# GNN residual layer-norm kernel: per-strip degree chain moved from VectorE to GpSimd, with finer hand-over of the U blocks between ACT, DVE, GpSimd and PE

A Trainium2 kernel in raw Bass, reviewed for correctness before it was run.

## The reference

~~~python
import numpy as np
import jax
import jax.numpy as jnp
def _softmax(x, axis=-1):
    return jax.nn.softmax(x, axis=axis)
def _gelu(x):
    return jax.nn.gelu(x, approximate=True)
def _silu(x):
    return jax.nn.silu(x)
def _sigmoid(x):
    return jax.nn.sigmoid(x)
def _layernorm(x, axis=-1, eps=1e-05):
    m = jnp.mean(x, axis=axis, keepdims=True)
    v = jnp.var(x, axis=axis, keepdims=True)
    return (x - m) / jnp.sqrt(v + eps)
def _scatter_add(tgt, idx, src, axis=0):
    return tgt.at[idx].add(src)
def _segment_sum(src, seg, n):
    return jax.ops.segment_sum(src, seg, n)
kernel_name = 'mk_adj_resnorm_d1_adj_r2_472f15'
def setup_inputs(seed: int=0):
    np.random.seed(seed)
    _w = jnp.asarray
    def _rec_inputs():
        import jax
        import jax.numpy as jnp
        _gk = jax.random.key(seed)
        x = 7.22e-05 + 1 * jax.random.normal(jax.random.fold_in(_gk, 1), (2048, 512), jnp.float32)
        _a = jax.random.bernoulli(jax.random.fold_in(_gk, 2), 0.000976562, (2048, 2048))
        _a = jnp.logical_or(_a, jnp.swapaxes(_a, -1, -2))
        _a = jnp.logical_or(_a, jnp.eye(2048, dtype=bool))
        _af = _a.astype(jnp.float32)
        _d = jnp.maximum(_af.sum(-1), 1.0) ** (-0.5)
        _af = _af * _d[..., :, None] * _d[..., None, :]
        adj = _af
        return (x, adj)
    x, adj = _rec_inputs()
    def _L0_gnn_setup():
        import jax, jax.numpy as jnp
        import numpy as np
        N = 4096
        D = 512
        def adjacent_mat(adj):
            adj = adj + jnp.eye(adj.shape[0], dtype=adj.dtype)
            deg = jnp.sum(adj, axis=1)
            dinv = jnp.where(deg > 0, deg ** (-0.5), 0.0).astype(adj.dtype)
            return dinv[:, None] * adj * dinv[None, :]
        key = jax.random.key(seed)
        k1, k2 = jax.random.split(key)
        x = jax.random.normal(k1, (N, D), dtype=jnp.float32)
        Coefficient2 = 1e-08 * jnp.ones((N, N), dtype=jnp.float32)
        A = jax.random.uniform(k2, (N, N), dtype=jnp.float32)
        return {'x': x, 'Coefficient2': Coefficient2, 'A': A}
    _L0_gnn_all = _L0_gnn_setup()
    _L0_gnn_in = {k: v for k, v in _L0_gnn_all.items() if k in ()}
    del _L0_gnn_all
    return {'x': x, 'adj': adj}
def reference(x, adj):
    import jax
    import jax.numpy as jnp
    def _L0_gnn_ref(x, Coefficient2, A):
        import jax, jax.numpy as jnp
        import numpy as np
        N = 4096
        D = 512
        def adjacent_mat(adj):
            adj = adj + jnp.eye(adj.shape[0], dtype=adj.dtype)
            deg = jnp.sum(adj, axis=1)
            dinv = jnp.where(deg > 0, deg ** (-0.5), 0.0).astype(adj.dtype)
            return dinv[:, None] * adj * dinv[None, :]
        A_c = jax.lax.stop_gradient(A)
        adj = adjacent_mat((A_c + A_c.T) * 0.5)
        y = Coefficient2 @ adj
        y = y @ x
        return y
    x = _layernorm(x + _L0_gnn_ref(x, adj, adj), axis=-1)
    return x
_drawn_inputs = setup_inputs
def setup_inputs(seed=0):
    import zlib
    import numpy as np
    out = dict(_drawn_inputs(seed))
    spreads = {}
    factors = {}
    for name, (base, spread) in spreads.items():
        noise = np.random.default_rng([zlib.crc32(name.encode()), seed]).standard_normal(out[name].shape)
        drawn = base * np.exp(spread * noise) if base else spread * noise
        out[name] = jnp.asarray(drawn.astype(out[name].dtype))
    for name, factor in factors.items():
        out[name] = (out[name] * factor).astype(out[name].dtype)
    return out
~~~

## The kernel before

This version passed the check below.

~~~python
from contextlib import ExitStack
import concourse.bass as bass
from concourse import mybir
P = 128
F32 = mybir.dt.float32
F32R = mybir.dt.float32r
ALU = mybir.AluOpType
ACT = mybir.ActivationFunctionType
LN_EPS = 1e-5
DEG_MIN = 1e-34
RING_R = 4
BATCH = 4
PIECES = 4
def gnn_resnorm_kernel(nc: bass.Bass, x: bass.AP, adj: bass.AP, out: bass.AP):
    N, D = x.shape
    NB = N // P
    GROUPS = [range(0, 6), range(6, 11), range(11, 16)]
    assert N == 2048 and D == 512 and GROUPS[-1][-1] == NB - 1
    GW = len(GROUPS[0]) * P
    G1 = len(GROUPS[1])
    UX_STEP = NB - len(GROUPS[0])
    HALF = NB // 2
    def batches(j):
        rows = [("row", c, min(BATCH, NB - c)) for c in range(j, NB, BATCH)]
        cols = [("col", r, min(BATCH, NB - r)) for r in range(j + 1, NB, BATCH)]
        return rows + cols
    BATCHES = [batches(j) for j in range(NB)]
    BATCH_BASE = [sum(len(b) for b in BATCHES[:j]) for j in range(NB + 1)]
    AHEAD = 4
    STRIPS = [[2], [3], [4, 5]] + [[j + 3] if j + 3 < NB else [] for j in range(3, NB)]
    def between_products(j):
        return [(i, n) for i in STRIPS[j] for n in range(len(BATCHES[i]))] if j >= 0 else []
    with ExitStack() as ctx:
        top = [(nc.sbuf_base + 31) // 32 * 32]
        def at(name, shape, dt, offset):
            return nc.alloc_sbuf_tensor_at(name, [P, *shape], dt, offset=offset)
        def sb(name, shape, dt):
            size = 4
            for n in shape:
                size *= n
            top[0] += (size + 31) // 32 * 32
            return at(name, shape, dt, top[0] - (size + 31) // 32 * 32)
        AT = sb("AT", [NB, N], F32)
        uh_at = top[0]
        UH = sb("UH", [NB, D], F32R)
        ul_at = top[0]
        UL = sb("UL", [NB, D], F32R)
        strip_row = at("strip_row", [RING_R, N], F32, uh_at)
        ux = at("ux", [NB, D], F32, ul_at)
        strip_col = at("strip_col", [2, NB - 1, P], F32, ul_at + 8 * D * 4)
        slots_at = top[0]
        SLOT = 2 * D + 2 * GW
        sb("slots", [2, SLOT], F32)
        def in_slot(name, shape, dt, skip):
            return [at(f"{name}{i}", shape, dt, slots_at + (i * SLOT + skip) * 4) for i in range(2)]
        ZH = in_slot("ZH", [D], F32R, 0)
        ZL = in_slot("ZL", [D], F32R, D)
        MH = in_slot("MH", [GW], F32R, 2 * D)
        ML = in_slot("ML", [GW], F32R, 2 * D + GW)
        ATH = in_slot("ATH", [HALF, P], F32R, 0)
        ATL = in_slot("ATL", [HALF, P], F32R, HALF * P)
        xr = sb("xr", [2, D], F32)
        outr = sb("outr", [2, D], F32)
        natural = [at("natural0", [G1 * P], F32, top[0] - 2 * D * 4),
                   at("natural1", [G1 * P], F32, uh_at + 13 * D * 4)]
        ident = sb("ident", [P], F32)
        rowsum = sb("rowsum", [NB], F32)
        deg = sb("deg", [NB], F32)
        degc = sb("degc", [NB], F32)
        mask = sb("mask", [NB], F32)
        root = sb("root", [NB], F32)
        inv = sb("inv", [NB], F32)
        corr = sb("corr", [NB], F32)
        corr2 = sb("corr2", [NB], F32)
        dinv = sb("dinv", [NB], F32)
        dinv_half = sb("dinv_half", [NB], F32)
        dinv_sq = sb("dinv_sq", [NB], F32)
        stats = sb("stats", [2, 6], F32)
        meanvar = sb("meanvar", [2, 2], F32)
        ln = sb("ln", [2, 8], F32)
        banks = [ctx.enter_context(nc.psum_tensor(f"bank{i}", [P, 512], F32)) for i in range(8)]
        def acc(m):
            return banks[m % 8]
        TB = banks[6:8]
        def sem(name):
            return ctx.enter_context(nc.semaphore(name))
        piece_in = [sem(f"piece_in{i}") for i in range(PIECES)]
        row_in = [sem(f"row_in{i}") for i in range(RING_R)]
        col_in = [sem(f"col_in{i}") for i in range(2)]
        nat_in = [sem(f"nat_in{i}") for i in range(2)]
        x_in = [sem(f"x_in{i}") for i in range(2)]
        ux_in = [sem(f"ux_in{i}") for i in range(3)]
        out_done = [sem(f"out_done{i}") for i in range(2)]
        ident_ready = sem("ident_ready")
        tr_done = sem("tr_done")
        tr_copied = sem("tr_copied")
        msum_done = sem("msum_done")
        deg_chain = sem("deg_chain")
        degc_ready = sem("degc_ready")
        root_done = sem("root_done")
        dinv_ready = sem("dinv_ready")
        mh_done = sem("mh_done")
        ml_done = sem("ml_done")
        zh_done = sem("zh_done")
        zl_done = sem("zl_done")
        prod_done = sem("prod_done")
        ex_done = sem("ex_done")
        u_done = sem("u_done")
        uh_done = sem("uh_done")
        ul_done = sem("ul_done")
        ath_done = sem("ath_done")
        atl_done = sem("atl_done")
        half_done = sem("half_done")
        y_read = sem("y_read")
        ln_chain = sem("ln_chain")
        var_ready = sem("var_ready")
        lroot_done = sem("lroot_done")
        o_ready = sem("o_ready")
        LAST1 = 3 * NB
        def row_nth(j):
            return 16 * (j // RING_R + (j % RING_R > 0))
        def nth(s, slot):
            return 8 * s + (16 - 8 * slot)
        WIDTHS = [len(g) for g in GROUPS]
        PAIRS = [NB * sum(WIDTHS[:g]) for g in range(4)]
        def through(g, k):
            return PAIRS[g] + WIDTHS[g] * (k + 1)
        def complete(g, m):
            return through(g, NB - 2) + m - GROUPS[g][0] + 1
        def block(ap, k):
            return ap[bass.ts(k, P), :]
        ctx_block = ctx.enter_context(nc.Block())
        @ctx_block.sync
        def _(sp):
            def load_x(k, s, slot):
                sp.dma_start(xr[:, slot, :], block(x, k)).then_inc(x_in[slot], 16)
            def load_ux(g, blocks):
                for m in blocks:
                    sp.dma_start(ux[:, m, :], block(x, m)).then_inc(ux_in[g], 16)
            def load_rows(j):
                if j >= RING_R:
                    sp.wait_ge(ml_done, j - RING_R + 1)
                if j == 0:
                    for n in range(PIECES):
                        cols = slice(n * N // PIECES, (n + 1) * N // PIECES)
                        sp.dma_start(strip_row[:, 0, cols], block(adj, 0)[:, cols]).then_inc(piece_in[n], 16)
                else:
                    sp.dma_start(strip_row[:, j % RING_R, :], block(adj, j)).then_inc(row_in[j % RING_R], 16)
            def load_cols(j):
                if j >= 2:
                    sp.wait_ge(tr_copied, BATCH_BASE[j - 1])
                sp.dma_start(strip_col[:, j % 2, 0:NB - 1 - j, :],
                             adj[(j + 1) * P:N, j * P:(j + 1) * P].rearrange("(r p) c -> p r c", p=P)
                             ).then_inc(col_in[j % 2], 16)
            for j in range(RING_R):
                load_rows(j)
                load_cols(j)
                if j < 2:
                    load_x(j, j, j)
            for j in range(2, NB):
                if j + 2 < NB:
                    load_rows(j + 2)
                sp.wait_ge(zl_done, j - 1)
                load_x(j, j, j % 2)
                if j + 2 < NB - 1:
                    load_cols(j + 2)
                if j == UX_STEP - 2:
                    load_ux(0, GROUPS[0])
            def load_step(g, k, s, slot):
                sp.wait_ge(ml_done, s - 1)
                m0 = GROUPS[g][0]
                sp.dma_start(natural[slot][:, :], block(adj, k)[:, m0 * P:(m0 + G1) * P]
                             ).then_inc(nat_in[slot], 16)
                sp.wait_ge(zl_done, s - 1)
                load_x(k, s, slot)
            for g in (1, 2):
                load_step(g, 0, g * NB, 0)
                load_step(g, 1, g * NB + 1, 1)
                sp.wait_ge(tr_copied, BATCH_BASE[NB])
                load_ux(g, GROUPS[g])
                with sp.Fori(1, NB // 2) as i:
                    for slot in range(2):
                        load_step(g, 2 * i + slot, 2 * i + (g * NB + slot), slot)
            sp.wait_ge(zl_done, LAST1 - 1)
            load_x(0, 0, 0)
            sp.wait_ge(zl_done, LAST1)
            load_x(1, 0, 1)
            def store(m, slot):
                sp.wait_ge(o_ready, m + 1)
                sp.dma_start(block(out, m), outr[:, slot, :]).then_inc(out_done[slot], 16)
            with sp.Fori(0, NB // 2 - 1) as i:
                for slot in range(2):
                    store(2 * i + slot, slot)
                    load_x(2 * i + (2 + slot), 0, slot)
            for slot in range(2):
                store(NB - 2 + slot, slot)
            for slot in range(2):
                sp.wait_ge(out_done[slot], 16 * (NB // 2))
        @ctx_block.gpsimd
        def _(pool):
            nc.gpsimd.memset(ident[:, :], 0.0).then_inc(ident_ready, 1)
            pool.wait_ge(ident_ready, 1)
            nc.gpsimd.affine_select(out=ident[:, :], in_=ident[:, :], compare_op=ALU.not_equal, fill=1.0,
                                    base=0, pattern=[[-1, P]], channel_multiplier=1).then_inc(ident_ready, 1)
            with pool.Fori(0, NB) as m:
                pool.wait_ge(uh_done, m + 1)
                one = bass.ds(m, 1)
                nc.gpsimd.tensor_tensor(UL[:, one, :], ux[:, one, :], UH[:, one, :].bitcast(F32), ALU.subtract
                                        ).then_inc(ul_done, 1)
        @ctx_block.scalar
        def _(act):
            def copy_batch(j, n):
                kind, first, count = BATCHES[j][n]
                b = BATCH_BASE[j] + n
                act.wait_ge(tr_done, b + 1)
                src = TB[b % 2][:, 0:count * P]
                if kind == "col":
                    dst = AT[:, j, first * P:(first + count) * P]
                else:
                    dst = AT[:, first:first + count, j * P:(j + 1) * P]
                    src = src.rearrange("p (n c) -> p n c", n=count)
                nc.scalar.activation(dst, src, ACT.Copy).then_inc(tr_copied, 1)
            def z_high(k, s, slot):
                act.wait_ge(x_in[slot], nth(s, slot))
                nc.scalar.activation(ZH[slot][:, :], xr[:, slot, :], ACT.Copy, scale=dinv[:, bass.ds(k, 1)]
                                     ).then_inc(zh_done, 1)
            def ex_scale(m):
                nc.scalar.activation(ux[:, m, :], ux[:, m, :], ACT.Copy, scale=dinv_sq[:, m:m + 1]
                                     ).then_inc(ex_done, 1)
            def u_high(blocks):
                for m in blocks:
                    act.wait_ge(u_done, m + 1)
                    nc.scalar.activation(UH[:, m, :], ux[:, m, :], ACT.Copy).then_inc(uh_done, 1)
            def degree_root(j):
                act.wait_ge(degc_ready, j + 1)
                nc.scalar.activation(root[:, j:j + 1], degc[:, j:j + 1], ACT.Sqrt).then_inc(root_done, 1)
            for j in range(2):
                for n in range(len(BATCHES[j])):
                    copy_batch(j, n)
                if j == 0:
                    degree_root(0)
            for j in range(NB):
                if 0 < j <= AHEAD:
                    degree_root(j)
                if j >= 2:
                    act.wait_ge(prod_done, through(0, j - 2))
                act.wait_ge(msum_done, j + 1)
                nc.scalar.activation(MH[j % 2][:, :], strip_row[:, j % RING_R, 0:GW], ACT.Copy
                                     ).then_inc(mh_done, 1)
                act.wait_ge(dinv_ready, j + 1)
                z_high(j, j, j % 2)
                todo = between_products(j - 1)
                for i, n in todo[:2]:
                    copy_batch(i, n)
                if AHEAD <= j < NB - 1:
                    degree_root(j + 1)
                for i, n in todo[2:]:
                    copy_batch(i, n)
                if j >= UX_STEP:
                    if j == UX_STEP:
                        act.wait_ge(ux_in[0], 16 * len(GROUPS[0]))
                    ex_scale(j - UX_STEP)
            def split_high(g, k, s, slot, before):
                act.wait_ge(prod_done, before)
                z_high(k, s, slot)
                act.wait_ge(msum_done, s + 1)
                nc.scalar.activation(MH[slot][:, 0:G1 * P], natural[slot][:, :], ACT.Copy
                                     ).then_inc(mh_done, 1)
            for g in (1, 2):
                split_high(g, 0, g * NB, 0, through(g - 1, NB - 2))
                u_high(GROUPS[g - 1])
                split_high(g, 1, g * NB + 1, 1, through(g - 1, NB - 1))
                act.wait_ge(ux_in[g], 16 * G1)
                for m in GROUPS[g]:
                    ex_scale(m)
                with act.Fori(1, NB // 2) as i:
                    for slot in range(2):
                        split_high(g, 2 * i + slot, 2 * i + (g * NB + slot), slot,
                                   2 * WIDTHS[g] * i + through(g, slot - 2))
            def half_high(m, h):
                nc.scalar.activation(ATH[h][:, :, :], AT[:, h * HALF:(h + 1) * HALF, bass.ts(m, P)], ACT.Copy
                                     ).then_inc(ath_done, 1)
            def ln_root(m, slot):
                act.wait_ge(var_ready, m + 1)
                nc.scalar.activation(ln[:, slot, 1:2], ln[:, slot, 0:1], ACT.Sqrt).then_inc(lroot_done, 1)
            act.wait_ge(prod_done, through(2, NB - 2))
            half_high(0, 0)
            u_high(GROUPS[2])
            act.wait_ge(prod_done, PAIRS[3])
            half_high(0, 1)
            def columns_high(m, prev_slot):
                for h in range(2):
                    act.wait_ge(half_done, 2 * m + (h - 1))
                    half_high(m, h)
                ln_root(m - 1, prev_slot)
            columns_high(1, 0)
            with act.Fori(1, NB // 2) as i:
                for slot in range(2):
                    columns_high(2 * i + slot, 1 - slot)
            ln_root(NB - 1, 1)
        @ctx_block.vector
        def _(dve):
            def m_low(width, src, s, slot):
                dve.wait_ge(mh_done, s + 1)
                nc.vector.tensor_tensor(ML[slot][:, 0:width], src, MH[slot][:, 0:width].bitcast(F32),
                                        ALU.subtract).then_inc(ml_done, 1)
            def z_low(k, s, slot):
                dve.wait_ge(zh_done, s + 1)
                nc.vector.scalar_tensor_tensor(out=ZL[slot][:, :], in0=xr[:, slot, :],
                                               scalar=dinv[:, bass.ds(k, 1)],
                                               in1=ZH[slot][:, :].bitcast(F32),
                                               op0=ALU.mult, op1=ALU.subtract).then_inc(zl_done, 1)
            LINKS = 7
            def link(ins, j, n):
                ins.then_inc(deg_chain, 1)
                dve.wait_ge(deg_chain, LINKS * j + n)
            def row_sums(j):
                c = slice(j, j + 1)
                dve.wait_ge(tr_copied, BATCH_BASE[j + 1])
                if j > 0:
                    dve.wait_ge(row_in[j % RING_R], row_nth(j))
                strip = strip_row[:, j % RING_R, :]
                nc.vector.scalar_tensor_tensor(out=strip, in0=strip, scalar=1.0, in1=AT[:, j, :], op0=ALU.mult,
                                               op1=ALU.add, accum_out=rowsum[:, c]).then_inc(msum_done, 1)
                dve.wait_ge(msum_done, j + 1)
                link(nc.vector.tensor_scalar(deg[:, c], rowsum[:, c], 0.5, 1.0, ALU.mult, ALU.add), j, 1)
                nc.vector.tensor_scalar(degc[:, c], deg[:, c], DEG_MIN, None, ALU.max).then_inc(degc_ready, 1)
                nc.vector.tensor_scalar(mask[:, c], deg[:, c], 0.0, None, ALU.is_gt).then_inc(deg_chain, 1)
            def degree(j):
                c = slice(j, j + 1)
                dve.wait_ge(root_done, j + 1)
                link(nc.vector.reciprocal(inv[:, c], root[:, c]), j, 3)
                dve.wait_ge(degc_ready, j + 1)
                link(nc.vector.scalar_tensor_tensor(out=corr[:, c], in0=inv[:, c], scalar=degc[:, c], in1=inv[:, c],
                                                    op0=ALU.mult, op1=ALU.mult), j, 4)
                link(nc.vector.tensor_scalar(corr2[:, c], corr[:, c], -0.5, 1.5, ALU.mult, ALU.add), j, 5)
                link(nc.vector.tensor_scalar(dinv[:, c], inv[:, c], corr2[:, c], mask[:, c], ALU.mult, ALU.mult), j, 6)
                nc.vector.tensor_tensor(dinv_sq[:, c], dinv[:, c], dinv[:, c], ALU.mult).then_inc(dinv_ready, 1)
                nc.vector.tensor_scalar(dinv_half[:, c], dinv[:, c], 0.5, None, ALU.mult).then_inc(deg_chain, 1)
            for j in range(NB):
                if j <= AHEAD:
                    row_sums(j)
                    degree(j)
                ahead = AHEAD <= j < NB - 1
                if ahead:
                    row_sums(j + 1)
                m_low(GW, strip_row[:, j % RING_R, 0:GW], j, j % 2)
                z_low(j, j, j % 2)
                if ahead:
                    degree(j + 1)
            def finish_u(g):
                for m in GROUPS[g]:
                    dve.wait_ge(prod_done, complete(g, m))
                    dve.wait_ge(ex_done, m + 1)
                    nc.vector.scalar_tensor_tensor(out=ux[:, m, :], in0=acc(m)[:, :], scalar=dinv_half[:, m:m + 1],
                                                   in1=ux[:, m, :], op0=ALU.mult, op1=ALU.add).then_inc(u_done, 1)
            def split_low(g, k, s, slot):
                m0 = GROUPS[g][0]
                dve.wait_ge(nat_in[slot], nth(s, slot) - 8 * NB)
                nc.vector.tensor_tensor(natural[slot][:, :], natural[slot][:, :],
                                        AT[:, bass.ds(k, 1), m0 * P:(m0 + G1) * P].rearrange("p o c -> p (o c)"),
                                        ALU.add).then_inc(msum_done, 1)
                z_low(k, s, slot)
                m_low(G1 * P, natural[slot][:, :], s, slot)
            dve.wait_ge(deg_chain, LINKS * NB)
            for g in (1, 2):
                split_low(g, 0, g * NB, 0)
                finish_u(g - 1)
                split_low(g, 1, g * NB + 1, 1)
                with dve.Fori(1, NB // 2) as i:
                    for slot in range(2):
                        split_low(g, 2 * i + slot, 2 * i + (g * NB + slot), slot)
            def half_low(m, h):
                dve.wait_ge(ath_done, 2 * m + (h + 1))
                nc.vector.tensor_tensor(ATL[h][:, :, :], AT[:, h * HALF:(h + 1) * HALF, bass.ts(m, P)],
                                        ATH[h][:, :, :].bitcast(F32), ALU.subtract).then_inc(atl_done, 1)
            LN_LINKS = 6
            def layer_norm(m, slot, first):
                def link(ins, n):
                    ins.then_inc(ln_chain, 1)
                    dve.wait_ge(ln_chain, LN_LINKS * m + n)
                veps, root_, inv_, c1, c2, rstd = (ln[:, slot, n:n + 1] for n in range(6))
                r = xr[:, slot, :]
                dve.wait_ge(half_done, 2 * m + 2)
                dve.wait_ge(x_in[slot], nth(m, slot) + 8 * LAST1)
                nc.vector.tensor_tensor(r, banks[slot][:, :], r, ALU.add).then_inc(y_read, 1)
                dve.wait_ge(y_read, m + 1)
                link(nc.vector.bn_stats(stats[:, slot, :], r), 1)
                nc.vector.memset(veps, LN_EPS)
                link(nc.vector.bn_aggr(meanvar[:, slot, :], stats[:, slot, :]), 2)
                nc.vector.tensor_tensor(veps, meanvar[:, slot, 1:2], veps, ALU.add).then_inc(var_ready, 1)
                dve.wait_ge(lroot_done, m + 1)
                link(nc.vector.reciprocal(inv_, root_), 3)
                link(nc.vector.scalar_tensor_tensor(out=c1, in0=inv_, scalar=veps, in1=inv_,
                                                    op0=ALU.mult, op1=ALU.mult), 4)
                link(nc.vector.tensor_scalar(c2, c1, -0.5, 1.5, ALU.mult, ALU.add), 5)
                link(nc.vector.tensor_scalar(rstd, inv_, c2, None, ALU.mult), 6)
                if not first:
                    dve.wait_ge(out_done[slot], 8 * m - 8 * slot)
                nc.vector.tensor_scalar(outr[:, slot, :], r, meanvar[:, slot, 0:1], rstd, ALU.subtract, ALU.mult
                                        ).then_inc(o_ready, 1)
            half_low(0, 0)
            finish_u(2)
            half_low(0, 1)
            for m in (1, 2, 3):
                half_low(m, 0)
                half_low(m, 1)
                layer_norm(m - 1, (m - 1) % 2, first=m < 3)
            with dve.Fori(2, NB // 2) as i:
                for slot in range(2):
                    half_low(2 * i + slot, 0)
                    half_low(2 * i + slot, 1)
                    layer_norm(2 * i + (slot - 1), 1 - slot, first=False)
            layer_norm(NB - 1, 1, first=False)
        @ctx_block.tensor
        def _(pe):
            def transpose_batch(j, n):
                kind, first, count = BATCHES[j][n]
                b = BATCH_BASE[j] + n
                if j == 0 and kind == "row":
                    pe.wait_ge(piece_in[first // BATCH], 16)
                elif n == 0:
                    pe.wait_ge(row_in[j % RING_R], row_nth(j))
                if kind == "col" and first == j + 1:
                    pe.wait_ge(col_in[j % 2], 16 * (j // 2 + 1))
                if b >= 2:
                    pe.wait_ge(tr_copied, b - 1)
                for i in range(count):
                    if kind == "row":
                        src = strip_row[:, j % RING_R, (first + i) * P:(first + i + 1) * P]
                    else:
                        src = strip_col[:, j % 2, first + i - j - 1, :]
                    last = nc.tensor.transpose(TB[b % 2][:, i * P:(i + 1) * P], src, ident[:, :])
                last.then_inc(tr_done, 1)
            def products(bank, wh, wl, mh, ml, start, stop):
                nc.tensor.matmul(bank, wh, ml, start=start, stop=False)
                nc.tensor.matmul(bank, wl, mh, start=False, stop=False)
                return nc.tensor.matmul(bank, wh, mh, start=False, stop=stop)
            def contract(group, s, slot, start=False, stop=False, between=None):
                pe.wait_ge(ml_done, s + 1)
                pe.wait_ge(zl_done, s + 1)
                for n, m in enumerate(group):
                    if start and m >= 8:
                        pe.wait_ge(u_done, m - 7)
                    cols = slice(n * P, (n + 1) * P)
                    last = products(acc(m)[:, :], MH[slot][:, cols], ML[slot][:, cols],
                                    ZH[slot][:, :], ZL[slot][:, :], start, stop)
                    last.then_inc(prod_done, 1)
                    if between:
                        between(n)
            pe.wait_ge(ident_ready, 2)
            for j in range(2):
                for n in range(len(BATCHES[j])):
                    transpose_batch(j, n)
            for j in range(NB):
                todo = between_products(j)
                if j < AHEAD - 1:
                    rounds = [[]] * 5 + [todo]
                else:
                    cuts = [q * len(todo) // 5 for q in range(6)]
                    rounds = [[]] + [todo[p:q] for p, q in zip(cuts, cuts[1:])]
                def between(n):
                    for i, q in rounds[n]:
                        transpose_batch(i, q)
                contract(GROUPS[0], j, j % 2, start=j == 0, stop=j == NB - 1, between=between)
            pe.wait_ge(tr_copied, BATCH_BASE[NB])
            for g in (1, 2):
                group = GROUPS[g]
                contract(group, g * NB, 0, start=True)
                with pe.Fori(0, NB // 2 - 1) as i:
                    for n, slot in ((1, 1), (2, 0)):
                        contract(group, 2 * i + (g * NB + n), slot)
                contract(group, (g + 1) * NB - 1, 1, stop=True)
            def column(m, slot):
                for h in range(2):
                    pe.wait_ge(atl_done, 2 * m + (h + 1))
                    for n in range(HALF):
                        k = h * HALF + n
                        last = products(banks[slot][:, :], ATH[h][:, n, :], ATL[h][:, n, :],
                                        UH[:, k, :], UL[:, k, :], k == 0, k == NB - 1)
                    last.then_inc(half_done, 1)
                    if h == 0:
                        pe.wait_ge(ul_done, NB)
            pe.wait_ge(u_done, GROUPS[2][0] - 1)
            pe.wait_ge(ul_done, HALF)
            column(0, 0)
            column(1, 1)
            with pe.Fori(1, NB // 2) as i:
                for slot in range(2):
                    pe.wait_ge(y_read, 2 * i + (slot - 1))
                    column(2 * i + slot, slot)
def kernel(x, adj):
    import numpy as np
    import concourse.bacc as bacc
    from concourse.bass_utils import run_bass_kernel_spmd
    nc = bacc.Bacc("TRN2", target_bir_lowering=False, num_devices=1, dynamic_dma_scratch_size=1024)
    arrays, args = {}, []
    for name, a in (("x", x), ("adj", adj)):
        a = np.ascontiguousarray(a)
        arrays[f"in_{name}"] = a
        args.append(nc.dram_tensor(f"in_{name}", a.shape, mybir.dt.from_np(a.dtype), kind="ExternalInput").ap())
    args.append(nc.dram_tensor("out_0", x.shape, F32, kind="ExternalOutput").ap())
    gnn_resnorm_kernel(nc, *args)
    r = run_bass_kernel_spmd(nc, [arrays], core_ids=[0])
    return r.results[0]["out_0"]
~~~

## The change

The change takes the small per-strip degree arithmetic (`deg`, `degc`, `mask`, `corr`, `corr2`, `dinv`, `dinv_sq`, `dinv_half`) off VectorE and runs it on the otherwise idle GpSimd engine. VectorE keeps only the row sums and the reciprocal, which are handed over through `msum_done` and a new semaphore `inv_done`. At group boundaries `finish_u` and `u_high` are each split around the group's second step, so that PE's next products are not held up by the whole evacuation. The first output column now waits for `UL` block by block instead of for half of it.

~~~diff
--- before.py
+++ after.py
@@ -95,8 +95,10 @@
         tr_done = sem("tr_done")
         tr_copied = sem("tr_copied")
         msum_done = sem("msum_done")
         deg_chain = sem("deg_chain")
+        LINKS = 6
+        inv_done = sem("inv_done")
         degc_ready = sem("degc_ready")
         root_done = sem("root_done")
         dinv_ready = sem("dinv_ready")
         mh_done = sem("mh_done")
@@ -201,8 +203,25 @@
             nc.gpsimd.memset(ident[:, :], 0.0).then_inc(ident_ready, 1)
             pool.wait_ge(ident_ready, 1)
             nc.gpsimd.affine_select(out=ident[:, :], in_=ident[:, :], compare_op=ALU.not_equal, fill=1.0,
                                     base=0, pattern=[[-1, P]], channel_multiplier=1).then_inc(ident_ready, 1)
+            def link(ins, j, n):
+                ins.then_inc(deg_chain, 1)
+                pool.wait_ge(deg_chain, LINKS * j + n)
+            for j in range(NB):
+                c = slice(j, j + 1)
+                pool.wait_ge(msum_done, j + 1)
+                link(nc.gpsimd.tensor_scalar(deg[:, c], rowsum[:, c], 0.5, 1.0, ALU.mult, ALU.add), j, 1)
+                nc.gpsimd.tensor_scalar(degc[:, c], deg[:, c], DEG_MIN, None, ALU.max).then_inc(degc_ready, 1)
+                nc.gpsimd.tensor_scalar(mask[:, c], deg[:, c], 0.0, None, ALU.is_gt).then_inc(deg_chain, 1)
+                pool.wait_ge(degc_ready, j + 1)
+                pool.wait_ge(inv_done, j + 1)
+                link(nc.gpsimd.tensor_scalar(corr[:, c], inv[:, c], degc[:, c], inv[:, c], ALU.mult, ALU.mult), j, 3)
+                link(nc.gpsimd.tensor_scalar(corr2[:, c], corr[:, c], -0.5, 1.5, ALU.mult, ALU.add), j, 4)
+                link(nc.gpsimd.tensor_scalar(dinv[:, c], inv[:, c], corr2[:, c], mask[:, c], ALU.mult, ALU.mult), j, 5)
+                nc.gpsimd.tensor_tensor(dinv_sq[:, c], dinv[:, c], dinv[:, c], ALU.mult).then_inc(dinv_ready, 1)
+                nc.gpsimd.tensor_scalar(dinv_half[:, c], dinv[:, c], 0.5, None, ALU.mult).then_inc(deg_chain, 1)
+                pool.wait_ge(deg_chain, LINKS * j + 6)
             with pool.Fori(0, NB) as m:
                 pool.wait_ge(uh_done, m + 1)
                 one = bass.ds(m, 1)
                 nc.gpsimd.tensor_tensor(UL[:, one, :], ux[:, one, :], UH[:, one, :].bitcast(F32), ALU.subtract
@@ -267,10 +286,11 @@
                 nc.scalar.activation(MH[slot][:, 0:G1 * P], natural[slot][:, :], ACT.Copy
                                      ).then_inc(mh_done, 1)
             for g in (1, 2):
                 split_high(g, 0, g * NB, 0, through(g - 1, NB - 2))
-                u_high(GROUPS[g - 1])
+                u_high(GROUPS[g - 1][:3])
                 split_high(g, 1, g * NB + 1, 1, through(g - 1, NB - 1))
+                u_high(GROUPS[g - 1][3:])
                 act.wait_ge(ux_in[g], 16 * G1)
                 for m in GROUPS[g]:
                     ex_scale(m)
                 with act.Fori(1, NB // 2) as i:
@@ -309,48 +329,31 @@
                 nc.vector.scalar_tensor_tensor(out=ZL[slot][:, :], in0=xr[:, slot, :],
                                                scalar=dinv[:, bass.ds(k, 1)],
                                                in1=ZH[slot][:, :].bitcast(F32),
                                                op0=ALU.mult, op1=ALU.subtract).then_inc(zl_done, 1)
-            LINKS = 7
-            def link(ins, j, n):
-                ins.then_inc(deg_chain, 1)
-                dve.wait_ge(deg_chain, LINKS * j + n)
             def row_sums(j):
-                c = slice(j, j + 1)
                 dve.wait_ge(tr_copied, BATCH_BASE[j + 1])
                 if j > 0:
                     dve.wait_ge(row_in[j % RING_R], row_nth(j))
                 strip = strip_row[:, j % RING_R, :]
                 nc.vector.scalar_tensor_tensor(out=strip, in0=strip, scalar=1.0, in1=AT[:, j, :], op0=ALU.mult,
-                                               op1=ALU.add, accum_out=rowsum[:, c]).then_inc(msum_done, 1)
-                dve.wait_ge(msum_done, j + 1)
-                link(nc.vector.tensor_scalar(deg[:, c], rowsum[:, c], 0.5, 1.0, ALU.mult, ALU.add), j, 1)
-                nc.vector.tensor_scalar(degc[:, c], deg[:, c], DEG_MIN, None, ALU.max).then_inc(degc_ready, 1)
-                nc.vector.tensor_scalar(mask[:, c], deg[:, c], 0.0, None, ALU.is_gt).then_inc(deg_chain, 1)
-            def degree(j):
-                c = slice(j, j + 1)
+                                               op1=ALU.add, accum_out=rowsum[:, j:j + 1]).then_inc(msum_done, 1)
+            def invert_root(j):
                 dve.wait_ge(root_done, j + 1)
-                link(nc.vector.reciprocal(inv[:, c], root[:, c]), j, 3)
-                dve.wait_ge(degc_ready, j + 1)
-                link(nc.vector.scalar_tensor_tensor(out=corr[:, c], in0=inv[:, c], scalar=degc[:, c], in1=inv[:, c],
-                                                    op0=ALU.mult, op1=ALU.mult), j, 4)
-                link(nc.vector.tensor_scalar(corr2[:, c], corr[:, c], -0.5, 1.5, ALU.mult, ALU.add), j, 5)
-                link(nc.vector.tensor_scalar(dinv[:, c], inv[:, c], corr2[:, c], mask[:, c], ALU.mult, ALU.mult), j, 6)
-                nc.vector.tensor_tensor(dinv_sq[:, c], dinv[:, c], dinv[:, c], ALU.mult).then_inc(dinv_ready, 1)
-                nc.vector.tensor_scalar(dinv_half[:, c], dinv[:, c], 0.5, None, ALU.mult).then_inc(deg_chain, 1)
+                nc.vector.reciprocal(inv[:, j:j + 1], root[:, j:j + 1]).then_inc(inv_done, 1)
             for j in range(NB):
                 if j <= AHEAD:
                     row_sums(j)
-                    degree(j)
+                    invert_root(j)
                 ahead = AHEAD <= j < NB - 1
                 if ahead:
                     row_sums(j + 1)
                 m_low(GW, strip_row[:, j % RING_R, 0:GW], j, j % 2)
                 z_low(j, j, j % 2)
                 if ahead:
-                    degree(j + 1)
-            def finish_u(g):
-                for m in GROUPS[g]:
+                    invert_root(j + 1)
+            def finish_u(g, blocks):
+                for m in blocks:
                     dve.wait_ge(prod_done, complete(g, m))
                     dve.wait_ge(ex_done, m + 1)
                     nc.vector.scalar_tensor_tensor(out=ux[:, m, :], in0=acc(m)[:, :], scalar=dinv_half[:, m:m + 1],
                                                    in1=ux[:, m, :], op0=ALU.mult, op1=ALU.add).then_inc(u_done, 1)
@@ -364,10 +367,11 @@
                 m_low(G1 * P, natural[slot][:, :], s, slot)
             dve.wait_ge(deg_chain, LINKS * NB)
             for g in (1, 2):
                 split_low(g, 0, g * NB, 0)
-                finish_u(g - 1)
+                finish_u(g - 1, GROUPS[g - 1][:4])
                 split_low(g, 1, g * NB + 1, 1)
+                finish_u(g - 1, GROUPS[g - 1][4:])
                 with dve.Fori(1, NB // 2) as i:
                     for slot in range(2):
                         split_low(g, 2 * i + slot, 2 * i + (g * NB + slot), slot)
             def half_low(m, h):
@@ -399,9 +403,9 @@
                     dve.wait_ge(out_done[slot], 8 * m - 8 * slot)
                 nc.vector.tensor_scalar(outr[:, slot, :], r, meanvar[:, slot, 0:1], rstd, ALU.subtract, ALU.mult
                                         ).then_inc(o_ready, 1)
             half_low(0, 0)
-            finish_u(2)
+            finish_u(2, GROUPS[2])
             half_low(0, 1)
             for m in (1, 2, 3):
                 half_low(m, 0)
                 half_low(m, 1)
@@ -470,21 +474,20 @@
                 with pe.Fori(0, NB // 2 - 1) as i:
                     for n, slot in ((1, 1), (2, 0)):
                         contract(group, 2 * i + (g * NB + n), slot)
                 contract(group, (g + 1) * NB - 1, 1, stop=True)
-            def column(m, slot):
+            def column(m, slot, first=False):
                 for h in range(2):
                     pe.wait_ge(atl_done, 2 * m + (h + 1))
                     for n in range(HALF):
                         k = h * HALF + n
+                        if first:
+                            pe.wait_ge(ul_done, k + 1)
                         last = products(banks[slot][:, :], ATH[h][:, n, :], ATL[h][:, n, :],
                                         UH[:, k, :], UL[:, k, :], k == 0, k == NB - 1)
                     last.then_inc(half_done, 1)
-                    if h == 0:
-                        pe.wait_ge(ul_done, NB)
             pe.wait_ge(u_done, GROUPS[2][0] - 1)
-            pe.wait_ge(ul_done, HALF)
-            column(0, 0)
+            column(0, 0, first=True)
             column(1, 1)
             with pe.Fori(1, NB // 2) as i:
                 for slot in range(2):
                     pe.wait_ge(y_read, 2 * i + (slot - 1))
~~~

## The check

The check is the build for the chip, then a run in the instruction-level simulator with its race detector on. The run must end, and the outputs must be finite and agree with the reference within bounds. The ways it can end:

A. it passes
B. a data race: two accesses to the same memory (SBUF, PSUM or DRAM) that nothing orders, a PSUM bank conflict among them
C. a semaphore race: a wait that different increments can meet, or an increment or clear that is not ordered with a wait and can change what the wait sees
D. deadlock or hang: instructions wait on each other for ever, whether the build finds the cycle, the simulator stops, or the run times out
E. NaN or inf turns up in an output or on the way
F. wrong values: finite, but they differ from the reference by more than the check allows
G. a read of memory that was never written or still holds another tile's data, or an access out of bounds
H. the build refuses the kernel: no space, an operand or instruction that the hardware rules do not allow, or a check of the builder such as low-precision accumulation
I. the chip stops the program with an error

## The review, before the run

**GpSimd degree chain (largest change).** Each strip increments `deg_chain` six times: `deg` (1), `mask` (2), `corr` (3), `corr2` (4), `dinv` (5), `dinv_half` (6). The links wait at `LINKS * j + 1`, `+3`, `+4`, `+5`, and the strip ends with `pool.wait_ge(deg_chain, LINKS * j + 6)`. Every wait equals the number of increments issued so far, so no later increment can meet it early. VectorE's `dve.wait_ge(deg_chain, LINKS * NB)` is 96 = 6·16, and covers the last `dinv_half`.

The Trainium skill's GPSIMD page says consecutive Pool instructions are not a barrier. Every dependent pair here has a wait, among them:
- `degc` and `mask` read `deg` after link 1.
- `corr` reads `inv` after `inv_done` and `degc` after `degc_ready`.
- `dinv` reads `mask` and `corr2` after count 4.
- `dinv_sq` and `dinv_half` read `dinv` after count 5.

**Cross-engine readers.**
- `rowsum`: written by VectorE's `accum_out`, read after `pool.wait_ge(msum_done, j + 1)`.
- `degc`: ACT waits `degc_ready`.
- `root`: VectorE waits `root_done`.
- `dinv`: ACT waits `dinv_ready`. VectorE's `z_low` waits `zh_done`, which ACT raises only after that wait, so the order is transitive.
- `dinv_sq`: `ex_scale` runs after ACT's `dinv_ready` wait.

**Waits removed from VectorE.** `dve.wait_ge(msum_done, j + 1)` is gone, and the Vector engine page says a same-engine read-after-write needs a semaphore. `m_low` reads the summed strip only after `mh_done`, which ACT raises after waiting `msum_done` at j + 1. That closes it. VectorE no longer reads `rowsum`.

**Cycles in the main loop.** For strip j+1: `row_sums(j+1)` → Pool `degc` → ACT `degree_root(j+1)` → VectorE `invert_root(j+1)` → Pool `dinv`. `invert_root(j+1)` sits after `z_low(j)`, which needs only strip j's `dinv`. At j = 4, `row_sums(5)` needs strips up to 5, copied by ACT at its j = 3. No cycle.

**Split `finish_u` and `u_high`.**
- g = 1: VectorE finishes blocks 0–3 before `split_low(1,1)`. ACT needs `u_done` 3 before `split_high(1,1)`. PE's blocks 8, 9, 10 need 1, 2, 3. All are below 4.
- ACT's `u_high` on 3–5 then waits for blocks 4 and 5. VectorE reaches them after `split_low(1,1)`, whose ACT half was already issued.
- g = 2: blocks 6–9 bring `u_done` to 10. ACT needs 9, and PE needs 4 to 8.
- Both sequences keep ascending block order, so counts still name blocks.

**PSUM.** Blocks 4 and 5 are read later from banks 4 and 5. Group 1 writes banks 6, 7, 0, 1, 2, and group 2 returns to 4 and 5 after `u_done` 5 and 6. Block 10 is in bank 2, unused by group 2 (3–7) and by the columns (0, 1). Columns start after `u_done` 10, which covers blocks 8 and 9 in those banks.

**Aliases.** `UH` 0–5 lies over `strip_row` slots 0 and 1, dead once step 15 has its `ML`. `natural1` lies over `UH` 13–14, which are written only after group 2's final products. The reordering touches neither.

**First column.** `pe.wait_ge(ul_done, k + 1)` covers both `UL[k]` and `UH[k]`, since Pool waited `uh_done`. Blocks 0–7 exist before group 2 ends. Blocks 11–15 need `finish_u(2)` and `u_high(GROUPS[2])`, which do not wait for this column. Column 0 ends having waited for 16, so later columns may drop the old wait.

**Numerics.** `corr` is still `(inv * degc) * inv`; all other formulas and the three-product split are unchanged. Each degree column is written once, so there is no reuse.

**Least trust.** The GpSimd `tensor_scalar` forms with two pointer scalars and with `is_gt`: the kernel did not use them on that engine before. Operands are fp32 `[P, 1]` in SBUF with matching dtypes, and no PSUM is involved. No rule in hand forbids them.

Chances: A 82, B 4, C 2, D 3, E 1, F 2, G 1, H 4, I 1.
Forecast: A.

## The result

The version passed the check.

## Which parts matter

Each of these was run through the same check:

- the change without its part at lines 479 to 486 (from `last = products(banks[slot][:, :], ATH[h][:, n, :], ATL[h][:, n, :],`) of the kernel before: passed the check

## Why

The run settles that the whole version passes. It also passed with lines 479 to 486 left as before: the first column then waits for `ul_done` 8 before it starts and 16 before its second half. The check accepts both ways of waiting for `UL`. The other parts were not left out singly (not run), so what follows rests on the code. Every slip named below is also not run.

**Degree chain on GpSimd.** Each strip raises `deg_chain` six times: `deg`, `mask`, `corr`, `corr2`, `dinv`, `dinv_half`. GpSimd waits for offsets 1, 3, 4, 5 and 6. At each wait, the target equals every increment issued so far. Offset 3 therefore means that both `mask` and `corr` are finished. A target of 2 there could have been met while `corr` was still being written, and `corr2` would then have raced with it.

VectorE's `dve.wait_ge(deg_chain, LINKS * NB)` asks for 6·16 = 96, exactly the total. Had `LINKS` stayed 7, GpSimd itself would have waited in strip 1 for 8 with only 7 issued, and the target of 112 would never have come.

**Hand-overs between engines.** One strip goes round as follows:
- VectorE raises `msum_done`, and GpSimd reads `rowsum` after it.
- GpSimd raises `degc_ready`, and ACT takes the root.
- ACT raises `root_done`, and VectorE takes the reciprocal.
- VectorE raises `inv_done`, and GpSimd finishes the strip and raises `dinv_ready`.

VectorE issues `row_sums(j + 1)` before `invert_root(j + 1)`. Between them, `z_low(j, j, j % 2)` needs only strip j's `dinv`, so the ring does not close. Moving `invert_root(j + 1)` ahead of `row_sums(j + 1)` would have closed it: VectorE would wait for a root whose sum stands later in its own code.

VectorE lost `dve.wait_ge(msum_done, j + 1)`. Its next reader of the summed strip, `m_low`, waits for `mh_done`. ACT raises that only after `act.wait_ge(msum_done, j + 1)`.

`z_low` now reads a `dinv` that another engine wrote. Its wait on `zh_done` covers this, because ACT waited for `dinv_ready` before `z_high`.

**Split at the group boundary.** For g = 1, ACT's code has `u_high(GROUPS[g - 1][:3])` before `split_high(1, 1)` and therefore needs `u_done` 3. VectorE's code has `finish_u(g - 1, GROUPS[g - 1][:4])` before `split_low(1, 1)` and brings it to 4. PE's blocks 8, 9 and 10 need 1, 2 and 3. For g = 2, VectorE brings it to 10, while ACT needs 9 and PE at most 8.

There is one block to spare. With `[:2]` on VectorE, ACT would wait in `u_high` for the third block. In VectorE's code that block would stand after `split_low`, which itself waits for the `zh_done` of the `split_high` that stands after `u_high` on ACT. That is a deadlock.

**PSUM banks left full for longer.** Blocks 4 and 5 stay in banks 4 and 5 while group 1 begins. Group 1 writes banks 6, 7, 0, 1 and 2. Group 2 returns to banks 4 and 5 only after `pe.wait_ge(u_done, m - 7)` gives 5 and 6. Block 10 sits in bank 2, which neither group 2 (banks 3 to 7) nor the columns (banks 0 and 1) touch.

**`UL` over `ux`.** The two share an address. GpSimd overwrites block m only after `pool.wait_ge(uh_done, m + 1)`, that is, after ACT has read it. GpSimd reaches this loop only when all sixteen degree strips are done. The first `u_high` comes after step 15's `z_high`, which needs the last strip, so this order delays nothing into a cycle.

**First column.** `pe.wait_ge(ul_done, k + 1)` precedes each block's products and ends at 16. Later columns therefore need no `ul_done` wait.

The evidence gives no times, so whether the change helps is open.

## On a chip

The pass covers ordering and values in the simulator; it does not show whether the small GpSimd operations run faster than they did on VectorE. The Trainium skill's SBUF page says a VectorE instruction with two SBUF inputs and a GpSimd instruction that reads SBUF take turns on a shared port, so the moved chain may be held up behind `row_sums` or `m_low`; nothing shown measures this.

## The review in hindsight

The forecast of a pass was right. Three steps decided it. One was the count of `deg_chain`, where "Every wait equals the number of increments issued so far". Another followed the removed VectorE wait to `mh_done`. The third set `u_done` side by side for VectorE, ACT and PE at both group boundaries: 4 against 3 and 3, then 10 against 9 and 8. Those are the places where a small slip would have raced or hung.

The place given least trust, the GpSimd `tensor_scalar` forms with two pointer scalars and with `is_gt`, was a fair choice. No rule in hand settled it, and the build accepted them.

There are two small gaps, neither of which changes the result. The paragraph on aliases leaves out `UL` over `ux`, which `uh_done` orders. It also calls slots 0 and 1 of `strip_row` dead "once step 15 has its `ML`". Those slots last hold strips 12 and 13, so they are free sooner.

## What to carry to other kernels

When a chain of small operations moves to another engine, recount its semaphore: each wait should equal all increments issued up to that point, and a wait on another engine that stands for the whole chain must equal the final total. For every wait removed from the old engine, find the next reader or writer and the wait that now covers it, even if it runs through a third engine. When an evacuation loop is split around another step, compare how far the producer gets before that step with what each consumer needs before its own matching step.
